# A change to a kernel

A Trainium2 kernel in Tile. Each change is traced through the code before it is run; then its result is given, and at the end why.

## The inputs

From the reference program:

~~~python
kernel_name = 'mk_adaln_d2_jaxref_r8_daa2c0'
~~~

The reference program's inputs, by name, type and shape:

~~~text
L0_attn_hidden_states: float32 [8, 512, 256]
L0_attn_w_qkv: float32 [256, 384]
L0_attn_k_pos: float32 [8, 16, 8]
L0_attn_v_pos: float32 [8, 16, 8]
L0_attn_k_cw1: float32 [128, 128]
L0_attn_k_cb1: float32 [128]
L0_attn_k_cw2: float32 [128, 8]
L0_attn_k_cb2: float32 [8]
L0_attn_v_cw1: float32 [128, 128]
L0_attn_v_cb1: float32 [128]
L0_attn_v_cw2: float32 [128, 8]
L0_attn_v_cb2: float32 [8]
L0_attn_mem_ck: float32 [8, 1, 8]
L0_attn_mem_cv: float32 [8, 1, 8]
L0_attn_w_gate: float32 [256, 96]
L0_attn_b_gate: float32 [96]
L0_attn_w_out: float32 [256, 256]
L0_ffn_gate_weight: float32 [32, 128, 256]
L0_ffn_up_weight: float32 [32, 128, 256]
L0_ffn_down_weight: float32 [32, 256, 128]
L0_ffn_topk_idx: int32 [2048, 4]
L0_ffn_topk_weight: float32 [2048, 4]
L0_c: float32 [8, 256]
L0_wmod: float32 [256, 1536]
L1_attn_c_attn_w: float32 [256, 768]
L1_attn_c_attn_b: float32 [768]
L1_attn_c_proj_w: float32 [256, 256]
L1_attn_c_proj_b: float32 [256]
L1_attn_cam_gate: float32 [128]
L1_attn_cam_w0: float32 [1]
L1_attn_cam_w1: float32 [1]
L1_ffn_ln_w: float32 [256]
L1_ffn_ff_ln_w: float32 [256]
L1_ffn_wq: float32 [256, 2048]
L1_ffn_wk: float32 [256, 512]
L1_ffn_wv: float32 [256, 512]
L1_ffn_wo: float32 [2048, 256]
L1_ffn_wg: float32 [256, 16]
L1_ffn_w1: float32 [16, 256, 256]
L1_ffn_w3: float32 [16, 256, 256]
L1_ffn_w2: float32 [16, 256, 256]
L1_c: float32 [8, 256]
L1_wmod: float32 [256, 1536]
~~~

## The kernel

This version passes the check below. Parts that the changes do not touch are left out, as marked.

~~~python
from contextlib import ExitStack
import numpy as np
import concourse.bass as bass
import concourse.tile as tile
from concourse import mybir
from concourse.masks import make_identity
from concourse._compat import with_exitstack
F32 = mybir.dt.float32
I32 = mybir.dt.int32
BF16 = mybir.dt.bfloat16
U32 = mybir.dt.uint32
AF = mybir.ActivationFunctionType
ALU = mybir.AluOpType
AX = mybir.AxisListType
PSUM = bass.MemoryType.PSUM
P = 128
B, S, D = 8, 512, 256
NT = S // P
NEG = -1.0e30
BIG = 3.0e38
EPS = 1e-5
H0, KV0, G0, DH0 = 32, 8, 4, 8
BLK = 16
NBLK = S // BLK
WIN = 64
# ... lines 26 to 32 left out
GROUPS = [range(0, B - 2), range(B - 2, B)]
R1 = [len(g) * NT * K1 + E1 for g in GROUPS]
def shape_constants():
# ... lines 36 to 49 left out
    same = p[:, None] // BLK == p[None, :] // BLK
# ... lines 51 to 54 left out
    masks.append(np.where(ok, 0.0, NEG))
    masks.append(np.where(ok & ((p[:, None] >= 64) | (p[None, :] >= 64)), 0.0, NEG))
    c["masks"] = np.stack(masks, axis=1)
    beta = np.arange(12)[None, :] - p[:, None] // BLK
# ... lines 59 to 73 left out
def laid_out(x):
# ... lines 75 to 85 left out
    a["pos"] = np.tile(np.concatenate(pos, axis=1), (P // BLK, 1))
    a["cw1"] = np.stack([np.tile(x[f"L0_attn_{n}_cw1"].reshape(BLK, DH0, P), (P // BLK, 1, 1)) for n in "kv"], axis=1)
    a["cb1"] = np.stack([x[f"L0_attn_{n}_cb1"] for n in "kv"], axis=1)
    a["kcw2"] = np.tile(x["L0_attn_k_cw2"], (1, 16))
    a["kcb2"] = np.tile(x["L0_attn_k_cb2"], 16)[:, None]
    a["vcw2"] = np.tile(x["L0_attn_v_cw2"], (1, G0))
    a["vcb2"] = np.tile(x["L0_attn_v_cb2"], G0)[None, :]
# ... lines 93 to 98 left out
    def chunks(m):
        return m.reshape(m.shape[0], 2, P, m.shape[2]).transpose(0, 2, 1, 3).reshape(m.shape[0], P, -1)
# ... lines 101 to 116 left out
    a["wo2"] = x["L1_ffn_wo"].reshape(2, 2, 2, 4, DH2, D).transpose(0, 3, 1, 2, 4, 5).reshape(2048, D)
    w1, w3, w2 = (chunks(x[f"L1_ffn_{n}"]).reshape(E1, P, 2, D) for n in ("w1", "w3", "w2"))
    a["we1"] = np.concatenate([np.stack([w1, w3], axis=3).reshape(E1, P, 4 * D), w2.reshape(E1, P, 2 * D)], axis=2)
    return {k: np.ascontiguousarray(v) for k, v in a.items()}
@with_exitstack
def program(ctx: ExitStack, tc: tile.TileContext, a: dict, out: bass.AP):
    nc = tc.nc
    turn = [0]
    def evac(o, i, pattern="VA"):
        turn[0] += 1
        if pattern[turn[0] % len(pattern)] == "V":
            nc.vector.tensor_copy(o, i)
        else:
            nc.scalar.copy(o, i)
    def load(pool, name, src=None, shape=None):
        src = a[name] if src is None else src
        t = pool.tile(list(shape or src.shape), src.dtype, name=name, tag=name)
        nc.sync.dma_start(t, src)
        return t
    def load_k(pool, name, queue=None):
        src = a[name]
        t = pool.tile([P, src.shape[0] // P, src.shape[1]], F32, name=name, tag=name)
        (queue or nc.sync).dma_start(t, src.rearrange("(k p) m -> p k m", p=P))
        return t
    def load_rows(pool, name):
        n = a[name].shape[1]
        t = pool.tile([P, n], F32, name=name, tag=name)
        nc.sync.dma_start(t, a[name].to_broadcast([P, n]))
        return t
    keep = ctx.enter_context(tc.tile_pool(name="keep", bufs=1))
    dp = ctx.enter_context(tc.tile_pool(name="dram", bufs=1, space=bass.MemoryType.DRAM))
    spill = [dp.tile([P, NT, D], F32, name=f"spill{b}", tag=f"spill{b}") for b in range(B)]
    spill2 = [dp.tile([P, NT, D], F32, name=f"spill2{b}", tag=f"spill2{b}") for b in range(B)]
    xs, ex = [], {}
    ident = keep.tile([P, P], F32, name="ident", tag="ident")
    make_identity(nc, ident)
    mhalf = keep.tile([P, NT], F32, name="mhalf", tag="mhalf")
# ... lines 154 to 156 left out
    none = keep.tile([P, 1], F32, name="none", tag="none")
    nc.gpsimd.memset(none, 0.0)
    ones_b = keep.tile([P, P], BF16, name="ones_b", tag="ones_b")
    nc.gpsimd.memset(ones_b, 1.0)
    lowtri_b = keep.tile([P, P], BF16, name="lowtri_b", tag="lowtri_b")
    nc.gpsimd.memset(lowtri_b, 1.0)
    nc.gpsimd.affine_select(lowtri_b, lowtri_b, pattern=[[-1, P]], compare_op=ALU.is_ge, fill=0.0, base=0, channel_multiplier=1)
    rows1 = [[dp.tile([n * P, D], F32, name=f"rows1_{w}{g}", tag=f"rows1_{w}{g}") for w in "xy"] for g, n in enumerate(R1)]
    for (xd, _), n in zip(rows1, R1):
# ... lines 166 to 169 left out
    with tc.tile_pool(name="modw", bufs=2) as mw, tc.tile_pool(name="modp", bufs=2, space=PSUM) as mp:
        for n in ("L0", "L1"):
            cT = mw.tile([P, 2, B], F32, name="cT", tag="cT")
            nc.sync.dma_start(cT, a[f"{n}_cT"].rearrange("(k p) b -> p k b", p=P))
            wm = mw.tile([P, 2, 6 * D], F32, name="wm", tag="wm")
            nc.sync.dma_start(wm, a[f"{n}_wmod"].rearrange("(k p) m -> p k m", p=P))
            sc = mw.tile([P, 2, B], F32, name="sc", tag="sc")
            nc.scalar.activation(sc, cT, AF.Silu)
            mt = keep.tile([P, 12, B], F32, name=f"modt_{n}", tag=f"modt_{n}")
            pt = mp.tile([P, 12, B], F32, name="pmt", tag="pmt")
# ... lines 180 to 185 left out
            mr = mw.tile([B, 6 * D], F32, name="modr", tag="modr")
            for j in range(3):
                pr = mp.tile([B, 512], F32, name="pmr", tag="pmr")
# ... lines 189 to 193 left out
            for j in (2, 5):
                v = mr[:, j * D:(j + 1) * D]
                sg = mw.tile([B, D], F32, name="sg", tag="sg")
                nc.vector.tensor_scalar(sg, v, 0.0, 2.0, ALU.is_ge, ALU.mult)
                ab = mw.tile([B, D], F32, name="ab", tag="ab")
                nc.vector.scalar_tensor_tensor(ab, v, -1.0, v, ALU.mult, ALU.max)
                nc.vector.tensor_scalar(ab, ab, 0.25, None, ALU.max)
                nc.vector.scalar_tensor_tensor(v, sg, -1.0, ab, ALU.add, ALU.mult)
            mod_t.append(mt)
            md = dp.tile([B, 6 * D], F32, name=f"modr_{n}", tag=f"modr_{n}")
            nc.sync.dma_start(md, mr)
            mod_r.append(md)
    def mod_rows(layer, b, first, n, pool, name):
        t = pool.tile([P, n * D], F32, name=name, tag=name)
        nc.sync.dma_start(t, mod_r[layer][b:b + 1, first * D:(first + n) * D].to_broadcast([P, n * D]))
        return t
    def rsqrt(pool, v, name):
        r = pool.tile([P, NT], F32, name=name, tag=name)
        nc.gpsimd.tensor_scalar(r, v, EPS, None, ALU.add)
        nc.gpsimd.tensor_tensor(r, r, mhalf, ALU.pow)
        return r
    def layer_norm(pool, xb):
        st = pool.tile([P, NT, 6], F32, name="ln_st", tag="ln_st")
        mv = pool.tile([P, NT, 2], F32, name="ln_mv", tag="ln_mv")
        for i in range(NT):
            nc.vector.bn_stats(st[:, i, :], xb[:, i, :])
            nc.vector.bn_aggr(mv[:, i, :], st[:, i, :])
        r = rsqrt(pool, mv[:, :, 1], "ln_r")
        xn = pool.tile([P, NT, D], F32, name="xn", tag="xn")
        for i in range(NT):
            nc.vector.tensor_scalar(xn[:, i, :], xb[:, i, :], mv[:, i, 0:1], r[:, i:i + 1], ALU.subtract, ALU.mult)
        return xn
    def features_first(xn, hT, psum, scale, shift=None):
        for k in range(2):
            pt = psum.tile([P, 512], F32, name="pT", tag="T")
            for i in range(NT):
                nc.tensor.transpose(pt[:, i * P:(i + 1) * P], xn[:, i, k * P:(k + 1) * P], ident)
            if shift is None:
                nc.vector.tensor_scalar(hT[:, k, :], pt, scale[k], None, ALU.mult)
            else:
                nc.vector.tensor_scalar(hT[:, k, :], pt, scale[k], shift[k], ALU.mult, ALU.add)
    def modulated(layer, half, b):
        mt, j = mod_t[layer], 6 * half
        return [mt[:, j + 2 + k, b:b + 1] for k in range(2)], [mt[:, j + k, b:b + 1] for k in range(2)]
    def attention0():
        with ExitStack() as cx:
            cp = cx.enter_context(tc.tile_pool(name="a0c", bufs=1))
            pS = cx.enter_context(tc.tile_pool(name="a0S", bufs=7, space=PSUM))
            pO = cx.enter_context(tc.tile_pool(name="a0O", bufs=1, space=PSUM))
# ... lines 243 to 248 left out
            nsin0 = cp.tile([P, NT, 4], F32, name="nsin0", tag="nsin0")
            nc.vector.tensor_scalar(nsin0, sin0, -1.0, None, ALU.mult)
            m1000 = cp.tile([P, 1], F32, name="m1000", tag="m1000")
            nc.gpsimd.memset(m1000, -1000.0)
            mb = cp.tile([P, 5, P], BF16, name="mb", tag="mb")
            idb = cp.tile([P, P], BF16, name="idb", tag="idb")
            nc.vector.tensor_copy(idb, ident)
            OWN, OLD, OLD0, WM, WM0 = range(5)
            NX = 5
            XA = [cp.tile([P, 2, G0, 4, 32], F32, name=f"XA{n}", tag=f"XA{n}") for n in range(NX)]
            XB = cp.tile([P, 2, G0, 4, 32], F32, name="XB", tag="XB")
            for t in XA + [XB]:
                nc.gpsimd.memset(t, 0.0)
            XK = [cp.tile([P, 2, 2, 4, 32], F32, name=f"XK{n}", tag=f"XK{n}") for n in range(2)]
            with tc.tile_pool(name="a0t", bufs=1) as tp:
# ... lines 264 to 267 left out
            KT = [cp.tile([P, 2, 2, 64 + S], F32, name=f"KT{n}", tag=f"KT{n}") for n in range(2)]
            V0 = [cp.tile([P, NT, 8, 48], F32, name=f"V0{n}", tag=f"V0{n}") for n in range(2)]
            V1 = [cp.tile([P, NT, 8, 32], F32, name=f"V1{n}", tag=f"V1{n}") for n in range(2)]
            VC = [cp.tile([P, 2, 4, 32], F32, name=f"VC{n}", tag=f"VC{n}") for n in range(2)]
# ... lines 272 to 278 left out
            wk = cx.enter_context(tc.tile_pool(name="a0w", bufs=2))
            wk1 = cx.enter_context(tc.tile_pool(name="a0w1", bufs=1))
            pp = cx.enter_context(tc.tile_pool(name="a0p", bufs=8))
            def bank(name):
                return pS.tile([P, 512], F32, name=name, tag="S")
            def rows(hq, w=32):
                return slice(32 * hq, 32 * hq + w)
            state = {}
            def prologue(b):
                st = state[b] = {}
                xb = st["x"] = wk.tile([P, NT, D], F32, name="xb", tag="xb")
                nc.sync.dma_start(xb, a["x"][b].rearrange("(i p) d -> p i d", p=P))
                xn = layer_norm(wk1, xb)
                hT = wk1.tile([P, 2, S], F32, name="hT", tag="hT")
                for k in range(2):
                    pt = bank("pT")
                    for i in range(NT):
                        nc.tensor.transpose(pt[:, i * P:(i + 1) * P], xn[:, i, k * P:(k + 1) * P], ident)
                    scale, shift = modulated(0, 0, b)
                    nc.vector.tensor_scalar(hT[:, k, :], pt, scale[k], shift[k], ALU.mult, ALU.add)
                st["ga"] = mod_rows(0, b, 2, 1, wk, "ga")
                yield
                qs = st["qs"] = wk1.tile([P, 2, S], F32, name="qs", tag="qs")
                for c in range(2):
                    pq = bank("pq")
                    for k in range(2):
                        nc.tensor.matmul(pq, wtok[:, k, c * P:(c + 1) * P], hT[:, k, :], start=k == 0, stop=k == 1)
                    nc.scalar.activation(qs[:, c, :], pq, AF.Copy, scale=SC0)
                yield
                kt, v0, v1 = KT[b % 2], V0[b % 2], V1[b % 2]
                kvp = wk1.tile([P, NT, P], F32, name="kvp", tag="kvp")
                gt = st["gt"] = wk.tile([P, NT, 2, 16, 3], F32, name="gt", tag="gt")
                for i in range(NT):
                    pk = bank("pk")
                    for k in range(2):
                        nc.tensor.matmul(pk[:, :480], hT[:, k, i * P:(i + 1) * P], wtok[:, k, :], start=k == 0, stop=k == 1)
                    r1 = wk.tile([P, 40, 4, 2], F32, name="r1", tag="r1")
                    r2 = wk.tile([P, 40, 4, 2], F32, name="r2", tag="r2")
# ... lines 317 to 344 left out
                for w in range(2):
                    xk = wk1.tile([P, NT, DH0, KV0, 8], F32, name="xk", tag="xk")
# ... lines 347 to 359 left out
                    hw = wk1.tile([P, KV0, NBLK], F32, name="hid", tag=f"hid{w}")
# ... lines 361 to 364 left out
                    )
                    hid.append(hw)
                    yield
                bc = st["bc"] = wk1.tile([P, 2, 16, NBLK], F32, name="bc", tag="bc")
# ... lines 369 to 371 left out
                ckr = wk1.tile([P, 2, 4, NBLK], F32, name="ckr", tag="ckr")
# ... lines 373 to 383 left out
                cv = wk1.tile([P, 2, 4, DH0], F32, name="cv", tag="cv")
# ... lines 385 to 391 left out
            def choose(b, i):
# ... lines 393 to 398 left out
                def turned(x, name, bufs, act=True):
                    o = wk.tile([P, 2, G0, P], F32, name=name, tag=name, bufs=bufs)
                    for hh in range(2):
                        pt = bank("pt")
                        for g in range(G0):
                            nc.tensor.transpose(pt[:, g * P:(g + 1) * P], x[:, hh, g].rearrange("p q s -> p (q s)"), ident)
                        nc.scalar.copy(o[:, hh].rearrange("p g t -> p (g t)"), pt)
                    return o
                qT = turned(xa, "qT", 2)
                sc = wk1.tile([P, 2, G0, 4, NBLK], F32, name="sc", tag="sc")
# ... lines 409 to 416 left out
                mx = wk.tile([P, H0], F32, name="mx", tag="mx")
                nc.vector.tensor_reduce(mx, scn, AX.X, ALU.max)
                imp = wk1.tile([P, KV0, NBLK], F32, name="imp", tag="imp")
# ... lines 420 to 427 left out
                im = wk.tile([P, KV0], F32, name="im", tag="im")
                nc.vector.tensor_reduce(im, imp, AX.X, ALU.max)
                nc.vector.tensor_scalar(im, im, 0.25, -1000.0, ALU.mult, ALU.max)
                ie = wk1.tile([P, KV0, NBLK], F32, name="ie", tag="ie")
                nc.vector.scalar_tensor_tensor(ie, imp, 0.25, im.unsqueeze(2).to_broadcast([P, KV0, NBLK]), ALU.mult, ALU.subtract)
                nc.scalar.activation(ie, ie, AF.Exp)
                thr = wk.tile([P, KV0], F32, name="thr", tag="thr")
# ... lines 435 to 439 left out
                if i:
                    m8 = wk.tile([P, KV0, 8], F32, name="m8", tag="m8")
                    top = wk1.tile([P, KV0, NBLK], F32, name="top", tag="top")
# ... lines 443 to 447 left out
                rep = wk1.tile([P, KV0, nb], F32, name="rep", tag="rep")
# ... lines 449 to 453 left out
                bm = wk1.tile([P, 2, G0, 4, nb], F32, name="bm", tag="bm")
                old = wk.tile([P, 2, G0, 4], F32, name="old", tag="old")
# ... lines 456 to 490 left out
                bw = wk1.tile([P, H0, nw], F32, name="bw", tag="bw")
                nc.gpsimd.tensor_tensor(bw, bmn[:, :, nb - nw:], band[:, 12 - nw:].unsqueeze(1).to_broadcast([P, H0, nw]), ALU.add)
                mw = wk.tile([P, H0], F32, name="mw", tag="mw")
# ... lines 494 to 501 left out
                mfn = wk.tile([P, 2, G0, 4], F32, name="mfn", tag="mfn")
                nc.vector.tensor_reduce(mfn.rearrange("p a g q -> p (a g q)"), bmn, AX.X, ALU.max)
                xs_ = [xa]
                if i >= 2:
                    xb = XB
                    nc.gpsimd.tensor_copy(xb.rearrange("p a g q s -> p (a g q) s")[:, :, :DH0], xa.rearrange("p a g q s -> p (a g q) s")[:, :, :DH0])
                    xs_.append(xb)
                for t, x in enumerate(xs_):
                    m = min(16, nb - 16 * t)
# ... lines 511 to 517 left out
            def attend(b, i):
# ... lines 519 to 522 left out
                ao = wk.tile([P, 2, 16, DH0], F32, name="ao", tag="ao")
                pending = []
                def epilogue(hh, po):
                    so = wk1.tile([P, G0, P], F32, name="so", tag="so")
                    nc.scalar.copy(so.rearrange("p g t -> p (g t)"), po)
                    pt = bank("pto")
                    for g in range(G0):
                        nc.tensor.transpose(pt[:, g * P:(g + 1) * P], so[:, g, :], ident)
                    o = pt.rearrange("p (n s) -> p n s", s=32)[:, :, :27].rearrange("p n (r e) -> p n r e", r=3)
                    rs = wk.tile([P, 16, 3], F32, name="rs", tag="rs")
                    nc.vector.reciprocal(rs, o[:, :, :, 8])
                    nc.vector.tensor_tensor(rs, rs, st["gt"][:, i, hh], ALU.mult)
                    tm = wk.tile([P, 16, 3, DH0], F32, name="tm", tag="tm")
# ... lines 536 to 538 left out
                    if hh:
# ... lines 540 to 543 left out
                        aT = wk.tile([P, 2, P], F32, name="aT", tag="aT")
# ... lines 545 to 548 left out
                        ty = wk.tile([P, D], F32, name="ty", tag="ty")
                        nc.vector.tensor_tensor(ty, py[:, :D], st["ga"], ALU.mult)
                        nc.gpsimd.tensor_tensor(st["x"][:, i, :], st["x"][:, i, :], ty, ALU.add)
                        nc.sync.dma_start(spill[b][:, i, :], st["x"][:, i, :])
                def values(hh, j, pe, po):
                    if j is None:
                        nc.tensor.matmul(po, vc[:, hh].rearrange("p q s -> p (q s)"), ecT[:, hh].rearrange("p g t -> p (g t)"), start=True, stop=False, skip_group_check=True)
                        return
                    for hq in range(4):
                        h = 4 * hh + hq
                        if j >= 0:
                            nc.tensor.matmul(po[rows(hq), :], v0[:, j, h, 9:41], pe[hq], start=False, stop=False, skip_group_check=True)
                        else:
                            for w in range(2):
                                v = v0[:, i, h, :32] if w else v1[:, i, h, :]
                                nc.tensor.matmul(
                                    po[rows(hq), :].rearrange("p (g w t) -> p w g t", g=G0, w=2)[:, w], v, pe[hq][:, w * 256:(w + 1) * 256].rearrange("p (g t) -> p g t", g=G0),
                                    start=False, stop=w == 1, skip_group_check=True)
                def flush():
                    while pending:
                        f, *args = pending.pop(0)
                        f(*args)
                for hh in range(2):
                    po = None
                    for j in list(range(i + 1)) + [-1]:
                        ps = [bank("pf") for _ in range(4)]
# ... lines 575 to 597 left out
                        for hq in range(4):
                            e = pp.tile([P, 512], F32, name="e", tag="e")
                            nc.scalar.activation(e, ps[hq], AF.Exp, scale=SC0)
                            pe.append(e)
                        flush()
                        if po is None:
                            po = pO.tile([P, 512], F32, name="po", tag="O")
                            pending.append((values, hh, None, None, po))
                        pending.append((values, hh, j, pe, po))
                        yield
                    pending.append((epilogue, hh, po))
                flush()
                yield
            def interleave(*gens):
                gens = [g for g in gens if g is not None]
                while gens:
                    for g in list(gens):
                        if next(g, StopIteration) is StopIteration:
                            gens.remove(g)
            interleave(prologue(0))
            interleave(choose(0, 0))
            pro = None
            for b in range(B):
                for i in range(NT):
                    nxt = choose(b, i + 1) if i + 1 < NT else choose(b + 1, 0) if b + 1 < B else None
                    interleave(attend(b, i), nxt, prologue(b + 1) if i == 2 and b + 1 < B else None)
    def ffn0():
        with ExitStack() as cx:
            cp = cx.enter_context(tc.tile_pool(name="f0c", bufs=1))
            wk = cx.enter_context(tc.tile_pool(name="f0w", bufs=2))
            wp = cx.enter_context(tc.tile_pool(name="f0e", bufs=3))
            pg = cx.enter_context(tc.tile_pool(name="f0g", bufs=2, space=PSUM))
            po = cx.enter_context(tc.tile_pool(name="f0o", bufs=2, space=PSUM))
            pT = cx.enter_context(tc.tile_pool(name="f0T", bufs=2, space=PSUM))
            nt = B0 * NT
            ti = cp.tile([P, nt, K0], I32, name="ti", tag="ti")
            nc.sync.dma_start(ti, a["tki"].rearrange("(n p) k -> p n k", p=P))
            tw = cp.tile([P, nt, K0], F32, name="tw", tag="tw")
            nc.sync.dma_start(tw, a["tkw"].rearrange("(n p) k -> p n k", p=P))
            tf = cp.tile([P, nt, K0], F32, name="tf", tag="tf")
            nc.vector.tensor_copy(tf, ti)
            wexp = cp.tile([P, nt, E0], F32, name="wexp", tag="wexp")
            full = [P, nt, E0]
            for k in range(K0):
                dst = wexp if k == 0 else wk.tile(full, F32, name="wtmp", tag="wtmp")
# ... lines 643 to 647 left out
            for b in range(B0):
                xn = layer_norm(wk, xs[b])
                hT = cp.tile([P, 2, S], F32, name=f"f0h{b}", tag=f"f0h{b}")
                features_first(xn, hT, pT, *modulated(0, 1, b))
                hTs.append(hT)
                ys.append(cp.tile([P, NT, D], F32, name=f"f0y{b}", tag=f"f0y{b}"))
            for e in range(E0):
                we = wp.tile([P, 768], F32, name="we", tag="we")
                nc.sync.dma_start(we, a["we0"][e])
                for b in range(B0):
                    g = pg.tile([P, 512], F32, name="g", tag="g")
                    u = pg.tile([P, 512], F32, name="u", tag="u")
# ... lines 660 to 662 left out
                    sg = wk.tile([P, S], F32, name="sg", tag="sg", bufs=3)
                    nc.scalar.activation(sg, g, AF.Silu)
                    nc.vector.tensor_tensor(sg, sg, u, ALU.mult)
                    for i in range(NT):
                        if i % 2 == 0:
                            o = po.tile([P, 2, D], F32, name="o", tag="o")
                        nc.tensor.matmul(o[:, i % 2, :], sg[:, i * P:(i + 1) * P], we[:, 512:768], start=True, stop=True)
                        w = wexp[:, b * NT + i, e:e + 1]
                        y = ys[b][:, i, :]
# ... lines 672 to 680 left out
    def attention1():
        with ExitStack() as cx:
            cp = cx.enter_context(tc.tile_pool(name="a1c", bufs=1))
            wk = cx.enter_context(tc.tile_pool(name="a1w", bufs=2))
            hp = cx.enter_context(tc.tile_pool(name="a1h", bufs=3))
            pmm = cx.enter_context(tc.tile_pool(name="a1mm", bufs=3, space=PSUM))
            pS = cx.enter_context(tc.tile_pool(name="a1S", bufs=2, space=PSUM))
            pT = cx.enter_context(tc.tile_pool(name="a1T", bufs=3, space=PSUM))
# ... lines 689 to 691 left out
            lw = cp.tile([P, 1], F32, name="lw", tag="lw")
# ... lines 693 to 697 left out
            def probabilities(lhs, rhs, dst):
                for i in range(NT):
                    ti = slice(i * P, (i + 1) * P)
                    ps = pS.tile([P, 512], F32, name="ps", tag="S")
                    for k, (l, r) in enumerate(zip(lhs, rhs)):
                        nc.tensor.matmul(ps, l[:, ti], r, start=k == 0, stop=k == len(lhs) - 1)
                    nm = hp.tile([P, 2], F32, name="nm", tag="nm")
                    nc.vector.tensor_reduce(nm[:, 0:1], ps, AX.X, ALU.max, negate=True)
                    nc.vector.tensor_scalar(nm[:, 0:1], nm[:, 0:1], SC1, None, ALU.mult)
                    pr = hp.tile([P, S], F32, name="pr", tag="pr")
# ... lines 708 to 710 left out
                    pt = pT.tile([P, 512], F32, name="pt", tag="T")
# ... lines 712 to 714 left out
            for b in range(B):
                xb = xs[b]
                xn = layer_norm(wk, xb)
                hT = wk.tile([P, 2, S], F32, name="hT", tag="hT")
                features_first(xn, hT, pT, *modulated(1, 0, b))
                ga = mod_rows(1, b, 2, 1, wk, "ga")
                qk = wk.tile([P, 4, S], F32, name="qk", tag="qk")
                for c in range(4):
                    pq = pmm.tile([P, 512], F32, name="pq", tag="mm")
                    for k in range(2):
                        nc.tensor.matmul(pq, caw[:, k, c * P:(c + 1) * P], hT[:, k, :], start=k == 0, stop=k == 1)
                    nc.scalar.activation(qk[:, c, :], pq, AF.Identity, bias=cab[:, c:c + 1])
                vt = wk.tile([P, NT, D], F32, name="vt", tag="vt")
                for i in range(NT):
                    pv = pmm.tile([P, 512], F32, name="pv", tag="mm")
                    for k in range(2):
                        nc.tensor.matmul(pv[:, :D], hT[:, k, i * P:(i + 1) * P], caw[:, k, 512:768], start=k == 0, stop=k == 1)
                    nc.vector.tensor_tensor(vt[:, i, :], pv[:, :D], cabv, ALU.add)
                prT = wk.tile([P, NT, S], F32, name="prT", tag="prT")
                probabilities([qk[:, 0, :]], [qk[:, 2, :]], prT)
                px = pmm.tile([P, 512], F32, name="px", tag="mm")
                for j in range(NT):
                    nc.tensor.matmul(px, vt[:, j, :P], prT[:, j, :], start=j == 0, stop=j == NT - 1)
                th = wk.tile([P, S], F32, name="th", tag="th")
                nc.scalar.activation(th, px, AF.Tanh, scale=camg)
                nc.vector.scalar_tensor_tensor(th, th, lw, qk[:, 0, :], ALU.mult, ALU.add)
                prT = wk.tile([P, NT, S], F32, name="prT", tag="prT")
                probabilities([th, qk[:, 1, :]], [qk[:, 2, :], qk[:, 3, :]], prT)
                cT = wk.tile([P, 2, S], F32, name="cT", tag="cT")
                for k in range(2):
                    px = pmm.tile([P, 512], F32, name="px", tag="mm")
# ... lines 746 to 748 left out
                for i in range(NT):
                    py = pmm.tile([P, 512], F32, name="py", tag="mm")
                    for k in range(2):
                        nc.tensor.matmul(py[:, :D], cT[:, k, i * P:(i + 1) * P], cpw[:, k, :], start=k == 0, stop=k == 1)
                    ty = wk.tile([P, D], F32, name="ty", tag="ty")
# ... lines 754 to 756 left out
    def mean_square(pool, src, name):
        ms = pool.tile([P, NT], F32, name=name, tag=name)
        for i in range(NT):
            sq = pool.tile([P, D], F32, name="sq", tag="sq")
            nc.vector.tensor_tensor_reduce(
                out=sq, in0=src[:, i, :], in1=src[:, i, :], scale=1.0 / D, scalar=0.0,
                op0=ALU.mult, op1=ALU.add, accum_out=ms[:, i:i + 1],
            )
        return ms
    def rms_norm(pool, src, bufs=None):
        r = rsqrt(pool, mean_square(pool, src, "rms_m"), "rms_r")
        xn = pool.tile([P, NT, D], F32, name="xn", tag="xn", bufs=bufs)
        for i in range(NT):
            nc.vector.tensor_scalar(xn[:, i, :], src[:, i, :], r[:, i:i + 1], None, ALU.mult)
        return xn
    def attention2():
        with ExitStack() as cx:
            cp = cx.enter_context(tc.tile_pool(name="a2c", bufs=1))
            wk = cx.enter_context(tc.tile_pool(name="a2w", bufs=1))
            w2 = cx.enter_context(tc.tile_pool(name="a2v", bufs=2))
            pS = cx.enter_context(tc.tile_pool(name="a2S", bufs=3, space=PSUM))
            pT = cx.enter_context(tc.tile_pool(name="a2T", bufs=2, space=PSUM))
            pav = cx.enter_context(tc.tile_pool(name="a2av", bufs=2, space=PSUM))
            pmm = cx.enter_context(tc.tile_pool(name="a2mm", bufs=1, space=PSUM))
            wk2, wv2, wq2, wo2 = (load_k(cp, n) for n in ("wk2", "wv2", "wq2", "wo2"))
            cos2, sin2, caus = (load(cp, n) for n in ("cos2", "sin2", "caus"))
            VT = [cp.tile([P, NT, 4, 3, DH2], F32, name=f"VT{n}", tag=f"VT{n}") for n in range(2)]
# ... lines 784 to 786 left out
            def rotated(w, col, hT, dst):
                tc_ = w2.tile([P, 2, S], F32, name="tc", tag="tc")
                ts_ = w2.tile([P, 2, S], F32, name="ts", tag="ts", bufs=1)
                for c in range(2):
                    pq = pmm.tile([P, 512], F32, name="pq", tag="mm")
                    for k in range(2):
                        nc.tensor.matmul(pq, w[:, k, col + c * P:col + (c + 1) * P], hT[:, k, :], start=k == 0, stop=k == 1)
                    nc.vector.tensor_tensor(tc_[:, c, :], pq, cos2, ALU.mult)
                    nc.vector.tensor_tensor(ts_[:, c, :], pq, sin2, ALU.mult)
# ... lines 796 to 802 left out
            def prologue(b):
                st = state[b] = {}
                h1 = xs[b]
                nc.sync.dma_start(spill[b], h1)
                xn = layer_norm(wk, h1)
                mr = mod_rows(1, b, 3, 2, wk, "mr")
                nc.gpsimd.tensor_tensor(h1, xn, mr[:, D:].unsqueeze(1).to_broadcast([P, NT, D]), ALU.mult)
                nc.gpsimd.tensor_tensor(h1, h1, mr[:, :D].unsqueeze(1).to_broadcast([P, NT, D]), ALU.add)
                yield
                hn = rms_norm(wk, h1)
                hT = st["hT"] = w2.tile([P, 2, S], F32, name="hT", tag="hT")
                features_first(hn, hT, pT, [lnw[:, 0, k:k + 1] for k in range(2)])
                yield
                st["k"] = []
                yield from keys(b, 0)
                yield from queries(b, 0)
                vt = VT[b % 2]
                for i in range(NT):
                    pv = pmm.tile([P, 512], F32, name="pv", tag="mm")
                    for k in range(2):
                        nc.tensor.matmul(pv, hT[:, k, i * P:(i + 1) * P], wv2[:, k, :], start=k == 0, stop=k == 1)
                    nc.scalar.copy(vt[:, i, :, 0:3:2, :], pv.rearrange("p (a h d) -> p a h d", a=4, h=2))
                    yield
            def keys(b, s):
                kT = w2.tile([P, 2, S], F32, name="kT", tag="kT")
                rotated(wk2, 256 * s, state[b]["hT"], kT)
                state[b]["k"].append(kT)
                yield
            def queries(b, sg):
                qT = state[b]["q", sg] = w2.tile([P, 2, S], F32, name="qT", tag="qT")
                rotated(wq2, sg * 256, state[b]["hT"], qT)
                yield
            def scores(b, sg, pr, i, PT):
                qT, kT = state[b]["q", sg], state[b]["k"][sg // 4]
                n = P * (i + 1)
                ps = [pS.tile([P, 512], F32, name="ps", tag="S") for _ in range(2)]
# ... lines 839 to 842 left out
                nm = w2.tile([P, 2], F32, name="nm", tag="nm", bufs=4)
                for h in range(2):
                    lf = w2.tile([P, S], F32, name="lf", tag="lf", bufs=5)
# ... lines 846 to 849 left out
                    nc.scalar.activation(lf[:, :n], lf[:, :n], AF.Exp, scale=-1.0, bias=nm[:, h:h + 1])
                    lfs.append(lf)
                return lfs
            def turn(i, lfs, PT):
                ti = slice(i * P, (i + 1) * P)
                for h in range(2):
                    pt = pT.tile([P, 512], F32, name="pt", tag="T")
                    for j in range(i + 1):
                        nc.tensor.transpose(pt[:, j * P:(j + 1) * P], lfs[h][:, j * P:(j + 1) * P], ident)
                    evac(PT[h][:, :i + 1, ti], pt[:, :P * (i + 1)].rearrange("p (j q) -> p j q", j=i + 1), "A")
            def values(b, sg, pr, h, PT, half, po):
                v = VT[b % 2][:, :, 2 * (sg // 4) + pr, h:h + 2, :].rearrange("p j o d -> p j (o d)")
                for j in (2 * half, 2 * half + 1):
                    nc.tensor.matmul(po[:, j * P:], v[:, j], PT[h][:, j, j * P:], start=j == 0, stop=j == NT - 1)
            def divide(h, po, oT):
                rows, other = (slice(64 * h, 64 * h + 64), slice(64 - 64 * h, 128 - 64 * h))
                sm = w2.tile([P, S], F32, name="sm", tag="sm", bufs=1)
                nc.vector.reciprocal(sm[rows, :], po[other, :])
                nc.vector.tensor_tensor(oT[rows, :], po[rows, :], sm[rows, :], ALU.mult)
            def output(b, sg, oTs):
                for i in range(0, NT, 2):
                    py = pmm.tile([P, 2, D], F32, name="py", tag="mm")
                    for u in range(2):
                        for c in range(4):
                            nc.tensor.matmul(py[:, u, :], oTs[c][:, (i + u) * P:(i + u + 1) * P], wo2[:, 2 * (sg - 1) + c, :], start=c == 0, stop=c == 3)
                    nc.vector.tensor_tensor(xs[b][:, i:i + 2, :], xs[b][:, i:i + 2, :], py, ALU.add)
                    yield
            for _ in prologue(0):
                pass
            def pair(name):
                return w2.tile([P, NT, S], F32, name=name, tag="PT", bufs=4).rearrange("p n t -> p (n t)")
            def after(b):
                yield from gating(b, wk, w2.tile([P, 2, S], F32, name="hf", tag="ts", bufs=1), (pT, "T"), (pmm, "mm"))
                for gi, g in enumerate(GROUPS):
                    if b == g[-1]:
                        yield from by_expert(gi, wk, pair, (pmm, "mm"))
            last, oTs, side, ready = None, [], [], None
            for b in range(B):
                for sg in range(8):
                    if sg < 7:
                        side.insert(0, queries(b, sg + 1))
                    if sg == 2:
                        side.insert(0, keys(b, 1))
                    if sg == 4 and b + 1 < B:
                        side.append(prologue(b + 1))
                    for pr in range(2):
                        PT = [w2.tile([P, NT, S], F32, name="PT", tag="PT", bufs=4) for _ in range(2)]
                        for i in range(NT):
                            lfs = scores(b, sg, pr, i, PT)
                            if last:
                                lb, lsg, lpr, lPT = last
                                h, half = i // 2, i % 2
                                if i == 0:
                                    oT = w2.tile([P, S], F32, name="oT", tag="oT", bufs=5)
                                    oTs.append(oT)
                                if half == 0:
                                    po = pav.tile([P, 512], F32, name="po", tag="av")
                                values(lb, lsg, lpr, h, lPT, half, po)
                                if half:
                                    divide(h, po, oT)
                                if i == 3 and lpr == 1 and lsg % 2:
                                    side.append(output(lb, lsg, oTs))
                                    oTs = []
                                    if lsg == 7:
                                        side.append(after(lb))
                            if side and next(side[0], StopIteration) is StopIteration:
                                side.pop(0)
                            if ready:
                                turn(*ready)
                            ready = (i, lfs, PT)
                        turn(*ready)
                        ready = None
                        last = (b, sg, pr, PT)
                    while side and (sg == 7 or len(side) > 2):
                        if next(side[0], StopIteration) is StopIteration:
                            side.pop(0)
            lb, lsg, lpr, lPT = last
            oT = w2.tile([P, S], F32, name="oT", tag="oT", bufs=5)
            for h in range(2):
                po = pav.tile([P, 512], F32, name="po", tag="av")
                for half in range(2):
                    values(lb, lsg, lpr, h, lPT, half, po)
                divide(h, po, oT)
            for _ in output(lb, lsg, oTs + [oT]):
                pass
    def gating(b, pool, hT, psT, psm):
        x2 = xs[b]
        nc.scalar.dma_start(spill2[b], x2)
        yield
        r = rsqrt(pool, mean_square(pool, x2, "rms_m"), "rms_r")
        yield
        for i in range(NT):
            nc.vector.scalar_tensor_tensor(x2[:, i, :], x2[:, i, :], r[:, i:i + 1], ex["lnw"], ALU.mult, ALU.mult)
        yield
        for k in range(2):
            pt = psT[0].tile([P, 512], F32, name="pT", tag=psT[1])
            for i in range(NT):
                nc.tensor.transpose(pt[:, i * P:(i + 1) * P], x2[:, i, k * P:(k + 1) * P], ident)
            nc.scalar.copy(hT[:, k, :], pt)
            yield
        pl = psm[0].tile([P, 512], F32, name="pl", tag=psm[1])
        for i in range(NT):
            for k in range(2):
                nc.tensor.matmul(pl[:, i * E1:(i + 1) * E1], hT[:, k, i * P:(i + 1) * P], ex["wg"][:, k, :], start=k == 0, stop=k == 1)
        lg = pool.tile([P, NT, E1], F32, name="lg", tag="lg")
        nc.vector.tensor_copy(lg, pl[:, :NT * E1].rearrange("p (i e) -> p i e", i=NT))
        m8 = pool.tile([P, NT, 8], F32, name="m8", tag="m8")
        i8 = pool.tile([P, NT, 8], U32, name="i8", tag="i8")
        for i in range(NT):
            nc.vector.max(m8[:, i, :], lg[:, i, :])
            nc.vector.max_index(i8[:, i, :], m8[:, i, :], lg[:, i, :])
        for gi, g in enumerate(GROUPS):
            if b in g:
                n0 = (b - g[0]) * NT
                nc.vector.tensor_copy(ex["fi"][gi][:, n0:n0 + NT, :], i8[:, :, :K1])
        gs = ex["gates"][:, b * NT:(b + 1) * NT, :]
        nc.vector.tensor_tensor(gs, m8[:, :, :K1], m8[:, :, 0:1].to_broadcast([P, NT, K1]), ALU.subtract)
        nc.scalar.activation(gs, gs, AF.Exp)
        yield
        gr = pool.tile([P, NT], F32, name="gr", tag="gr")
        nc.vector.tensor_reduce(gr, gs, AX.X, ALU.add)
        nc.vector.reciprocal(gr, gr)
        nc.vector.tensor_tensor(gs, gs, gr.unsqueeze(2).to_broadcast([P, NT, K1]), ALU.mult)
        yield
    def by_expert(gi, pool, big, psm):
        g, fi, pu, ne = GROUPS[gi], ex["fi"][gi], ex["pu"][gi], E1
        nt = len(g) * NT
        ng = K1 * nt
        c = ne * ng
# ... lines 979 to 987 left out
        for o in range(0, c, 512):
            m = min(512, c - o)
            pr = psm[0].tile([P, 512], F32, name="pr", tag=psm[1])
# ... lines 991 to 994 left out
        end = pool.tile([P, 4, ne], F32, name="end", tag="end")
        ci = pool.tile([P, ne], I32, name="ci", tag="ci")
        nc.vector.tensor_copy(end[:, 0, :], cum.rearrange("p (e g) -> p e g", e=ne)[:, :, ng - 1])
        for o in range(0, c, 512):
            m = min(512, c - o)
            pq = psm[0].tile([P, 512], F32, name="pq", tag=psm[1])
# ... lines 1001 to 1013 left out
        cmp = pool.tile([P, ne], F32, name="cmp", tag="cmp")
        te = pool.tile([P, 1], F32, name="te", tag="te")
# ... lines 1016 to 1018 left out
        pt = psm[0].tile([P, 512], F32, name="pte", tag=psm[1])
# ... lines 1020 to 1043 left out
    def experts1():
        with ExitStack() as cx:
            cp = cx.enter_context(tc.tile_pool(name="f1c", bufs=1))
            rp = cx.enter_context(tc.tile_pool(name="f1r", bufs=4))
            pg = cx.enter_context(tc.tile_pool(name="f1g", bufs=3, space=PSUM))
            po = cx.enter_context(tc.tile_pool(name="f1o", bufs=2, space=PSUM))
            pT = cx.enter_context(tc.tile_pool(name="f1T", bufs=3, space=PSUM))
            hf = cp.tile([P, 2, S], F32, name="hf", tag="hf")
            last = gating(B - 1, cp, hf, (pT, "T"), (po, "o"))
            next(last)
            wall = cp.tile([P, E1, 6 * D], F32, name="wall", tag="wall")
            for e in range(E1):
                nc.sync.dma_start(wall[:, e, :], a["we1"][e])
            for _ in last:
                pass
            ng = len(GROUPS[-1]) * NT * K1 * E1
            for _ in by_expert(len(GROUPS) - 1, cp, lambda n: cp.tile([P, ng], F32, name=n, tag=n), (po, "o")):
                pass
            st = {}
            def tokens(gi, t):
                xt = rp.tile([P, D], F32, name="xt", tag="xt", bufs=6)
                nc.sync.dma_start(xt, rows1[gi][0][t * P:(t + 1) * P, :])
                pt = pT.tile([P, 2, P], F32, name="pt", tag="T")
                for k in range(2):
                    nc.tensor.transpose(pt[:, k, :], xt[:, k * P:(k + 1) * P], ident)
                xT = st["x", gi, t] = rp.tile([P, 2, P], F32, name="xT", tag="xT")
                nc.vector.tensor_copy(xT, pt)
            def hidden(gi, t):
                e = st["e", gi, t] = nc.values_load(
                    ex["ti"][0:1, gi, t:t + 1], engines=(mybir.EngineType.PE,), min_val=0, max_val=E1 - 1,
                    skip_runtime_bounds_check_because="the experts are clipped to the last one")
                xT = st.pop(("x", gi, t))
                g = pg.tile([P, 512], F32, name="g", tag="g")
                for k in range(2):
                    nc.tensor.matmul(g, xT[:, k, :], wall[:, bass.ds(e, 1), k * 2 * D:(k + 1) * 2 * D], start=k == 0, stop=k == 1)
                sg = st["s", gi, t] = rp.tile([P, D], F32, name="sg", tag="sg")
                nc.scalar.activation(sg, g[:, :D], AF.Silu)
                nc.vector.tensor_tensor(sg, sg, g[:, D:], ALU.mult)
            def turned(gi, t):
                sg = st.pop(("s", gi, t))
                pt = pT.tile([P, 2, P], F32, name="pt", tag="T")
                for k in range(2):
                    nc.tensor.transpose(pt[:, k, :], sg[:, k * P:(k + 1) * P], ident)
                sT = st["t", gi, t] = rp.tile([P, 2, P], F32, name="sT", tag="sT")
                nc.scalar.copy(sT, pt)
            def outputs(gi, t):
                e, sT = st.pop(("e", gi, t)), st.pop(("t", gi, t))
                o = po.tile([P, 512], F32, name="o", tag="o")
                for k in range(2):
                    nc.tensor.matmul(o[:, :D], sT[:, k, :], wall[:, bass.ds(e, 1), (4 + k) * D:(5 + k) * D], start=k == 0, stop=k == 1)
                y = rp.tile([P, D], F32, name="y", tag="y")
                nc.scalar.copy(y, o[:, :D])
                nc.sync.dma_start(rows1[gi][1][t * P:(t + 1) * P, :], y)
            def combine(gi):
                g = GROUPS[gi]
                nt = len(g) * NT
                queue = []
                def add(acc, yk, b, i, k, last):
                    nc.vector.scalar_tensor_tensor(acc[:, i, :], yk, ex["gates"][:, b * NT + i, k:k + 1], acc[:, i, :], ALU.mult, ALU.add)
                    if last:
                        gb, xr = last
                        nc.vector.tensor_tensor(acc, acc, gb.unsqueeze(1).to_broadcast([P, NT, D]), ALU.mult)
                        nc.vector.tensor_tensor(acc, acc, xr, ALU.add)
                        nc.sync.dma_start(out[b].rearrange("(i p) d -> p i d", p=P), acc)
                for b in g:
                    gb = mod_rows(1, b, 5, 1, rp, "gb")
                    xr = rp.tile([P, NT, D], F32, name="xr", tag="xr", bufs=2)
                    acc = rp.tile([P, NT, D], F32, name="acc", tag="acc", bufs=2)
                    nc.scalar.dma_start(xr, spill[b])
                    nc.scalar.dma_start(acc, spill2[b])
                    for i in range(NT):
                        for k in range(K1):
                            q = k * nt + (b - g[0]) * NT + i
                            yk = rp.tile([P, D], F32, name="yk", tag="yk", bufs=14)
                            nc.gpsimd.indirect_dma_start(
                                out=yk, out_offset=None, in_=rows1[gi][1][:, :], in_offset=bass.IndirectOffsetOnAxis(ap=ex["pu"][gi][:, q:q + 1], axis=0))
                            queue.append((acc, yk, b, i, k, (gb, xr) if i == NT - 1 and k == K1 - 1 else None))
                            if len(queue) > 10:
                                add(*queue.pop(0))
                            yield
                for q in queue:
                    add(*q)
            order = [(gi, t) for gi in range(len(GROUPS)) for t in range(R1[gi])]
            rest = None
            with tc.manual_schedule(engines={mybir.EngineType.PE}):
                for n in range(-2, len(order) + 2):
                    if 0 <= n + 2 < len(order):
                        tokens(*order[n + 2])
                    if 0 <= n < len(order):
                        hidden(*order[n])
                    if 0 <= n - 1 < len(order):
                        turned(*order[n - 1])
                    if 0 <= n - 2 < len(order):
# ... lines 1137 to 1139 left out
                        elif rest:
                            for _ in range(2 + n % 2):
                                next(rest, None)
                for _ in rest:
                    pass
# ... lines 1145 to 1148 left out
    xp = ctx.enter_context(tc.tile_pool(name="xs", bufs=1))
    for b in range(B):
        xs.append(xp.tile([P, NT, D], F32, name=f"x{b}", tag=f"x{b}"))
        nc.scalar.dma_start(xs[b], spill[b])
    ex["wg"], ex["lnw"] = load_k(xp, "wg2"), load_rows(xp, "lnwr")
    ex["gates"] = xp.tile([P, B * NT, K1], F32, name="gates", tag="gates")
    ex["fi"] = [xp.tile([P, len(g) * NT, K1], F32, name=f"fi{n}", tag=f"fi{n}") for n, g in enumerate(GROUPS)]
    ex["pu"] = [xp.tile([P, len(g) * NT * K1], U32, name=f"pu{n}", tag=f"pu{n}") for n, g in enumerate(GROUPS)]
    ex["ti"] = xp.tile([1, len(GROUPS), P], I32, name="ti", tag="ti")
# ... lines 1158 to 1161 left out
def build(arrays):
    import concourse.bacc as bacc
    nc = bacc.Bacc("TRN2", target_bir_lowering=False, num_devices=1)
    aps = {
        name: nc.dram_tensor(f"in_{name}", v.shape, mybir.dt.from_np(v.dtype), kind="ExternalInput").ap()
        for name, v in arrays.items()
    }
    out = nc.dram_tensor("out_0", (B, S, D), F32, kind="ExternalOutput").ap()
    with tile.TileContext(nc) as tc:
        program(tc, aps, out)
    return nc
def kernel(**inputs):
    from concourse.bass_utils import run_bass_kernel_spmd as run
    arrays = {**laid_out({k: np.asarray(v) for k, v in inputs.items()}), **shape_constants()}
    nc = build(arrays)
    r = run(nc, [{f"in_{k}": v for k, v in arrays.items()}], core_ids=[0])
    return r.results[0]["out_0"]
~~~

## The check

Each version is built for the chip and then run in the instruction-level simulator with its race detector on. The run must end, and the outputs must be finite and agree with the reference within bounds. A version can fail by a data race, a semaphore race, a deadlock, NaN or inf, wrong values, a read of memory that it has not written, or a refusal by the build. The simulator fills memory that was never written with NaN and refuses most reads of bytes that still belong to an earlier tile. Tile gives a tile its slot at its first write; tiles of one tag take their slots in the order in which the code first writes them, while other ready work may be reordered; a deadlock over slots is found when the kernel is built. The race detector takes semaphore waits and drains, with what follows from them, as order. Queue order serves between TensorE's matmuls and transposes, except in the row-tile case below; on another engine it does not order a compute instruction's write after an earlier compute instruction's read, whatever the distance. It also counts as data races, when nothing orders them, two engines on one PSUM bank and 32-partition quadrant, reads included; two matmuls from different row tiles of one tiling mode into one bank and quadrant; and two Pool instructions in which different Q7 cores both read or both write the same 16 partitions, the cores being counted from each operand's start partition. A wait on an engine's compute instruction covers its earlier compute instructions. Most reads of SBUF or PSUM bytes last written under another tensor's name are refused, padding included.

## Change 1, to the kernel above

~~~diff
--- before.py
+++ after.py
@@ -883,7 +883,7 @@
                 for gi, g in enumerate(GROUPS):
                     if b == g[-1]:
                         yield from by_expert(gi, wk, pair, (pmm, "mm"))
-            last, oTs, side, ready = None, [], [], None
+            last, oTs, side, slow, ready = None, [], [], [], None
             for b in range(B):
                 for sg in range(8):
                     if sg < 7:
@@ -911,9 +911,10 @@
                                     side.append(output(lb, lsg, oTs))
                                     oTs = []
                                     if lsg == 7:
-                                        side.append(after(lb))
-                            if side and next(side[0], StopIteration) is StopIteration:
-                                side.pop(0)
+                                        slow.append(after(lb))
+                            for todo in [side or slow] + [slow] * (i % 2):
+                                if todo and next(todo[0], StopIteration) is StopIteration:
+                                    todo.pop(0)
                             if ready:
                                 turn(*ready)
                             ready = (i, lfs, PT)
@@ -923,6 +924,9 @@
                     while side and (sg == 7 or len(side) > 2):
                         if next(side[0], StopIteration) is StopIteration:
                             side.pop(0)
+            while slow:
+                if next(slow[0], StopIteration) is StopIteration:
+                    slow.pop(0)
             lb, lsg, lpr, lPT = last
             oT = w2.tile([P, S], F32, name="oT", tag="oT", bufs=5)
             for h in range(2):
@@ -1114,11 +1118,11 @@
                     for i in range(NT):
                         for k in range(K1):
                             q = k * nt + (b - g[0]) * NT + i
-                            yk = rp.tile([P, D], F32, name="yk", tag="yk", bufs=14)
+                            yk = rp.tile([P, D], F32, name="yk", tag="yk", bufs=20)
                             nc.gpsimd.indirect_dma_start(
                                 out=yk, out_offset=None, in_=rows1[gi][1][:, :], in_offset=bass.IndirectOffsetOnAxis(ap=ex["pu"][gi][:, q:q + 1], axis=0))
                             queue.append((acc, yk, b, i, k, (gb, xr) if i == NT - 1 and k == K1 - 1 else None))
-                            if len(queue) > 10:
+                            if len(queue) > 17:
                                 add(*queue.pop(0))
                             yield
                 for q in queue:
@@ -1138,7 +1142,7 @@
                         if order[n - 2] == (0, R1[0] - 1):
                             rest = combine(0)
                         elif rest:
-                            for _ in range(2 + n % 2):
+                            for _ in range(2):
                                 next(rest, None)
                 for _ in rest:
                     pass
~~~

### Trace

1. Hunks in order.
   - Hunk 1: a new Python list `slow` beside `side`, in `attention2`.
   - Hunk 2: `after(lb)` goes to `slow`, not `side`. Each `i` trip advances `side or slow` once, and `slow` once more when `i` is odd. Touches PSUM tag "mm" (`pmm`, bufs=1), PSUM tag "T", `w2` tag "ts" (bufs=1), "PT", `xs[b]` and `spill2[b]`.
   - Hunk 3: `slow` is emptied after all batches, before the last `values`/`divide`/`output`.
   - Hunk 4: `yk` bufs 14 to 20, queue limit 10 to 17.
   - Hunk 5: `combine` is stepped 2 times per trip, not 2 or 3.

2. When does `after(0)` start? The last pair of batch 0 is `last = (0, 7, 1, PT)`. Its `values` run in b=1, sg=0, pr=0. At sg=7 of b=0, `while side and (sg == 7 ...)` emptied `side`. So at b=1, sg=0, `side = [queries(1,1)]`. Trip i=0 runs its `rotated` and stops at its yield. Trip i=1 ends and pops it. Trip i=2 finds both lists empty. At i=3, `side.append(output(0, 7, oTs))` and `slow.append(after(0))` both run. The todo list is then `[side, slow]`, as i is odd.

3. First trip of both, at sg=0, pr=0, i=3. `next(output)` adds `py` into `xs[0][:, 0:2, :]` and yields. Then `next(after)` enters `gating` and issues `nc.scalar.dma_start(spill2[b], x2)`. Is `x2` finished here? `output` still has its `i=2` pass to do, adding into `xs[0][:, 2:4, :]`. That pass runs at pr=1, i=0. Tile keeps the read ahead of the later write, so no race arises, but `spill2[0]` rows of tiles 2 and 3 lack the sg 6 and 7 contribution (wo2 chunks 12 to 15 of 16). `combine` loads `acc` from `spill2[b]`, multiplies by `gb` (magnitude at least 0.25) and stores it. That is a value fault, if the kernel gets to run.

4. Next question: the yields of `gating` against tag "ts". `after` passes `w2.tile([P, 2, S], F32, name="hf", tag="ts", bufs=1)`. `rotated` uses `ts_ = w2.tile(..., tag="ts", bufs=1)`. One slot serves both. The resumptions of `gating` are:
   - 1: spill DMA.
   - 2: `mean_square` and `rsqrt`.
   - 3: scaling of `x2`.
   - 4: k=0 transposes and `nc.scalar.copy(hT[:, 0, :], pt)`.
   - 5: the same for k=1.
   - 6: the `pl` matmuls, the only readers of `hT`, and the top-k.
   - 7: the `gr` normalisation. 8: the end.

5. Old timing, for comparison. With `side = [output, after]`, b=1, sg=0, pr=1 gives output at i=0, its end at i=1, resumption 1 at i=2 and resumption 2 at i=3. At sg=1, `queries(1,2)` goes to the front: i=0 runs it, i=1 pops it, i=2 is resumption 3, i=3 is resumption 4. In pr=1, i=0 is resumption 5, i=1 is resumption 6. No `rotated` falls between resumptions 4 and 6, so `hf` is written and read out before the next `ts_`.

6. New timing.
   - sg=0, pr=0, i=3: resumption 1.
   - pr=1, i=0: `side` is `[output]`, which does its second half; `slow` is not advanced.
   - pr=1, i=1: output ends and is popped; `slow` gets resumption 2.
   - pr=1, i=2: `side` is empty, so `slow` gets resumption 3.
   - pr=1, i=3: the list is `[slow, slow]`, so resumptions 4 and 5. `hf` takes the "ts" slot.
   - sg=1: `side.insert(0, queries(1, 2))`.
   - pr=0, i=0: `side` is nonempty and i is even, so only `queries(1,2)` runs, with all of `rotated`.
   - pr=0, i=1: queries ends; `slow` gets resumption 6, the `pl` matmuls.

   So `ts_` of `queries(1,2)` is first written in the code after `hf` is written and before `hf` is read.

7. Can the scheduler work around that by running `pl` first? `ts_` cannot have its slot until `hf` is released, and the release depends on every accessor of `hf`, including the `pl` matmuls. `pl` is `psm[0].tile(..., tag=psm[1])`, which is `pmm`, tag "mm", and `pmm` has bufs=1. `rotated` allocates `pq = pmm.tile(..., tag="mm")` twice. The first `pq` is released only after `nc.vector.tensor_tensor(ts_[:, c, :], pq, sin2, ALU.mult)` has read it. That instruction writes `ts_`, so it waits for the slot `hf` holds. Tiles of one tag are first written in code order, so `pl` comes behind both `pq` tiles.

   The cycle: `ts_` waits for `hf`'s release, that waits for the `pl` matmuls, `pl` waits for the "mm" slot, and the "mm" slot waits for `pq`'s reader that writes `ts_`. Nothing in it depends on timing. Reordering other ready work does not open it, since each link is a slot or a data dependence. Lines 796 to 802 of `rotated` are not printed, but the allocations and the blocked write are.

8. Could an earlier point stop the build instead? In b=0 no `after` exists, so the order there is unchanged. In b=1 up to this point, "T" tiles `pT` are each written and copied out within one resumption. `rms_m`, `sq` and `rms_r` are consumed promptly too. No earlier stop is visible.

9. Hunk 3: the final `while slow` runs before the last `output(7, 7)`; `after(7)` is not in the list, because it is handled by `experts1`. Whatever is left belongs to batch 6 or earlier, so this drain adds no new hazard of its own.

10. Hunk 4: at most 18 entries wait in `queue` before one is popped, under 20 slots, so no slot cycle forms there. It adds 6 x 1 KiB = 6 KiB per partition to `rp`; the total over all pools depends on unprinted tiles too, so it is not summed here. Hunk 5 only slows `combine(0)`; `for _ in rest: pass` finishes it.

11. Weighing. Two faults stand: the early spill of `xs[b]` (wrong values) and the slot cycle between tags "ts" and "mm". The cycle is met when the kernel is built and is the same on every schedule, so it comes before any value is computed. The forecast is a deadlock found by the build, with wrong values as the fault behind it.

Verdict before the run: it deadlocks (chance of passing: 2 in 100).

### Result

The version deadlocked.

~~~text
DeadlockException: Deadlock detected!
Tile ln_mv_29025 (needed by I-29027, InstBNStatsAggregate from kernel.py::220) is waiting for a slot of tag 'ln_mv' (without tag= or offset=, a tile's tag is its name) of pool 'a2w' (bufs=1); all of that tag's slots are held by ln_mv_27004.
Tile mr_29042 (needed by I-29043, InstDMACopy from kernel.py::208) is waiting for a slot of tag 'mr' (without tag= or offset=, a tile's tag is its name) of pool 'a2w' (bufs=1); all of that tag's slots are held by mr_27021.
Tile ln_st_31045 (needed by I-31047, InstBNStats from kernel.py::219) is waiting for a slot of tag 'ln_st' (without tag= or offset=, a tile's tag is its name) of pool 'a2w' (bufs=1); all of that tag's slots are held by ln_st_29024.
Tile pq_24196 (needed by I-24197, InstMatmult from kernel.py::793) is waiting for a slot of tag 'mm' of pool 'a2mm' (bufs=1); all of that tag's slots are held by pq_24191.
Tile ts_24190 (needed by I-24195, InstTensorTensor from kernel.py::795) is waiting for a slot of tag 'ts' (without tag= or offset=, a tile's tag is its name) of pool 'a2v' (bufs=1); all of that tag's slots are held by hf_24010.
Tile xn_27016 (needed by I-27017, InstTensorScalarPtr from kernel.py::224) is waiting for a slot of tag 'xn' (without tag= or offset=, a tile's tag is its name) of pool 'a2w' (bufs=1); all of that tag's slots are held by xn_25040.
If the tiles on a line above must be live at the same time, raise bufs= for their tag or give some of them another tag.
  line 1180, in kernel: nc = build(arrays)
  line 1174, in build: with tile.TileContext(nc) as tc:
~~~

## Trying a fix

Steps 6 and 7 found the cycle: ts_24190 waits for hf_24010, and pq_24196 for pq_24191, whose reader is I-24195. A repair must read `hf` out within one resumption. Step 3's early spill is also cured if `after` is queued only once `output` has ended.

~~~diff
--- before.py
+++ after.py
@@ -875,4 +875,6 @@
                     nc.vector.tensor_tensor(xs[b][:, i:i + 2, :], xs[b][:, i:i + 2, :], py, ALU.add)
                     yield
+                if sg == 7 and b + 1 < B:
+                    slow.append(after(b))
             for _ in prologue(0):
                 pass
@@ -911,6 +913,4 @@
                                     side.append(output(lb, lsg, oTs))
                                     oTs = []
-                                    if lsg == 7:
-                                        slow.append(after(lb))
                             for todo in [side or slow] + [slow] * (i % 2):
                                 if todo and next(todo[0], StopIteration) is StopIteration:
@@ -951,5 +951,4 @@
                 nc.tensor.transpose(pt[:, i * P:(i + 1) * P], x2[:, i, k * P:(k + 1) * P], ident)
             nc.scalar.copy(hT[:, k, :], pt)
-            yield
         pl = psm[0].tile([P, 512], F32, name="pl", tag=psm[1])
         for i in range(NT):
~~~

Without the yields after the copies, no `rotated` can fall between the first write of `hf` and the `pl` matmuls, so neither "ts" nor "mm" closes a cycle. `after` now starts behind both additions into `xs[b]`, so `spill2[b]` is complete. No space is added here. The risk is `by_expert(0)`, whose left-out lines hold "PT" slots at new moments, and the larger `yk` ring, whose fit beside the other pools is not summed. A pass is more likely than not. Chance of passing: 72 in 100.

The patched version passed the check.

The run confirms that both edits together build and give right values; the early spill was never run alone, and the patched version was not run on a chip. The patch cures the fault for the check. It gives up two resumptions of `gating`, and `after` starts later than in change 1. "A repair must read `hf` out within one resumption" is too strong: a tag apart from `ts_` would also break the cycle, at a cost in space.

## Why change 1 failed

The deciding rule comes from the check's terms: tiles of one tag are first written in code order. With bufs=1, `pl` cannot pass the `pq` tiles written ahead of it in the code. In the kernel before the change, `after` stood in `side` behind `output`, and resumptions 4 to 6 of `gating` ran with no `rotated` between them.

On a chip. The build stops while the instructions are being ordered, so no program exists and nothing reaches a chip.

The trace in hindsight. Steps 6 and 7 decided it and hold. The message names the waits of `ts_` and of the second `pq`; it does not name `pl`, whose place behind that `pq` follows from the code order. Step 7 rested on printed allocations, with part of `rotated` unseen. The second fault, from step 3, was not run alone; the patched version does not have it, since `slow.append(after(b))` follows the last add of `output`. Step 10's queue count, at most 18 of 20 slots, holds. Its space sum was left open; the patched version keeps the 20 slots and builds, so the enlarged pool fits.

To carry over. When a change moves a generator to another place in an interleaving, list the tiles it holds across each `yield` and check whether the generators that can run there use up the slots of those tags, or of the tags that its own next steps need, while they wait for a tile that only those steps release.
